# A change to a kernel

A Trainium2 kernel in raw Bass. Each change is traced through the code before it is run; then its result is given, and at the end why.

## The inputs

From the reference program:

~~~python
kernel_name = 'mk_conv_preact_d4_conv_nchw16_r2_52a106'
~~~

The reference program's inputs, by name, type and shape:

~~~text
x: float32 [8, 16, 64, 64]
L0_conv_W: float32 [4, 4, 48, 48, 3, 3]
L0_conv_b: float32 [4, 4, 48]
L1_conv_weight: float32 [16, 16, 3, 3]
L2_conv_base_weight: float32 [16, 16, 9, 9]
L2_conv_spline_weight: float32 [16, 16, 9, 9, 8]
L2_conv_spline_scaler: float32 [16, 16, 9, 9]
L2_conv_bias_weight: float32 [16]
L3_conv_combinator: float32 [16, 144]
L3_conv_bias: float32 [16]
~~~

## The kernel

This version passes the check below. Parts that the changes do not touch are left out, as marked.

~~~python
from contextlib import ExitStack
import numpy as np
import concourse.bass as bass
from concourse import mybir
P = 128
C = 16
YI = 8
YB = 8
WD = 64
HT = 64
PW = WD + 2
PIX = YB * WD
B = 8
X_SPLIT = 5
OUT_SPLIT = 5
RING = 4
HALO = 2 * C
K3 = 3
NG = 3
KC = K3 * C
TAPS = 9
TRIPLE = 3
MAIN_TILES = NG * K3 * NG
TILES = MAIN_TILES + K3 * NG
FSLOTS = 8
BASES = 8
NJ = 2
FEATS = BASES + 1
CB_COLUMNS = 48
HALO_FEATS = 3
EDGE_TILES = HALO_FEATS
RING2 = 6
CHUNK = YB * PW
SLAB = CHUNK + 2 * PW
PIECE = 4 * CHUNK
KSLOT = 8 * CHUNK
SLOTS_K = 2
SLOTS_F = 3
SLOTS_S = 3
SLOTS_O = 4
RIGHT, UP, DOWN = range(3)
GN_EPS = 1e-5
class Count:
    def __init__(self):
        self.base, self.n = 0, 0
    def next(self):
        self.n += 1
        return self.base + self.n
    def enter(self, base):
        self.base, self.n = base, 0
class Cell:
    def __init__(self, k, n_in, outs):
        self.k, self.n_in, self.outs = k, n_in, outs
        self.m = m = len(outs)
        self.ry = {3: 2, 2: 4, 1: 8}[m]
        self.nb = HT // self.ry
        self.rows = m * self.ry * C
# ... lines 58 to 60 left out
        self.chunks = self.nb // YB
        self.kind = f"{n_in}{m}"
        self.pieces = 2 if self.kind == "33" else 1
        self.in_rows = 6 * C if self.kind == "12" else P
        self.dup_at = {"33": 2 * CHUNK, "13": 0, "22": 2 * CHUNK, "21": 2 * CHUNK}.get(self.kind)
def lattice():
    cells = []
    for col in range(4):
        for row in range(4):
            k = col * 4 + row
            n_in = 1 if col == 0 else 2 if row in (0, 3) else 3
            outs = []
            if col < 3:
                outs.append((RIGHT, k + 4, 0))
            elif row == 3:
                outs.append((RIGHT, None, 0))
            if row > 0 and col < 3:
                outs.append((UP, k + 3, 1))
            if row < 3:
                outs.append((DOWN, k + 1, 0 if col == 0 else 1 if row == 2 else 2))
            cells.append(Cell(k, n_in, outs))
    return cells
TERMS = {"33": [(0, 0, 0), (0, 1, 1), (0, 2, 2), (2 * CHUNK, 0, 3), (2 * CHUNK, 2, 4)],
         "13": [(0, 0, 0), (0, 2, 1)],
         "12": [(0, 0, 0), (0, 1, 1), (0, 2, 2)],
         "22": [(0, 0, 0), (0, 1, 1), (0, 2, 2), (2 * CHUNK, 0, 3), (2 * CHUNK, 2, 4)],
         "21": [(g * CHUNK, dx, g * K3 + dx) for g in range(2) for dx in range(K3)]
               + [(2 * CHUNK, 0, 6), (2 * CHUNK, 2, 7)],
         "31": [(g * CHUNK, dx, g * K3 + dx) for g in range(3) for dx in range(K3)]
               + [(3 * CHUNK, dx, 9 + dx) for dx in range(K3)]}
TILES_OF = {"33": 5, "13": 2, "12": 3, "22": 5, "21": 8, "31": 12}
SPLIT = {"33": 4 * CHUNK, "13": 4 * CHUNK, "12": 2 * CHUNK, "22": 4 * CHUNK, "21": 3 * CHUNK, "31": 4 * CHUNK}
W_AT = {5: 0, 9: 0, 6: 960, 10: 960, 0: 1920, 3: 1920, 1: 2688, 2: 3072,
        4: 3456, 8: 3456, 7: 4736, 11: 4736, 13: 6016, 14: 0, 12: 9216, 15: 9216}
WA_SIZE = 9216 + 2 * 8 * P
Z_AT, Z_SIZE = 6016, 3072
def kernel_rows(cell):
    ry = cell.ry
    k16 = C
    for g in range(cell.n_in):
        if cell.kind == "33" and g < 2 or cell.kind == "12":
            for r in range(ry):
                yield g, r, g * 4 * k16 + r * k16, 3, 0, 0, 3, 0
        elif cell.kind in ("33", "13"):
            tile = 3 if cell.kind == "33" else 0
            for r in range(ry):
                yield g, r, r * k16, 3, 0, 0, 1, tile
                yield g, r, 4 * k16 + r * k16, 3, 0, 1, 1, tile
                yield g, r, r * k16, 3, 0, 2, 1, tile + 1
        else:
            base, tile = (g * 4 * k16, 0) if cell.kind == "22" else (0, g * K3)
            for r in range(ry):
                first, last = max(r - 1, 0), min(r + 1, ry - 1)
                yield g, r, base + first * k16, last - first + 1, first - r + 1, 0, 3, tile
            for side, r, ky in ((0, 0, 0), (1, ry - 1, 2)):
                row = g * 2 * k16 + side * k16
                if cell.kind == "31":
                    yield g, r, row, 1, ky, 0, 3, 9
                else:
                    tile_b = 3 if cell.kind == "22" else 6
                    yield g, r, row, 1, ky, 0, 1, tile_b
                    yield g, r, 4 * k16 + row, 1, ky, 1, 1, tile_b
                    yield g, r, row, 1, ky, 2, 1, tile_b + 1
def banded_rows():
    for r in range(YI):
        first, last = max(r - 1, 0), min(r + 1, YI - 1)
        yield r, first * C, last - first + 1, first - r + 1
def input_loads(cell):
    ry, nq = cell.ry, cell.nq
    def halos(g, top, bottom, col):
        if nq > 1:
            yield top, C, col + CHUNK, nq - 1, g, ry - 1, 0, 0
        yield top, C, col, 1, g, YI - 1, 0, -1
        if nq > 1:
            yield bottom, C, col, nq - 1, g, 0, 1, 0
        yield bottom, C, col + (nq - 1) * CHUNK, 1, g, 0, 0, 1
    if cell.kind in ("33", "13", "12"):
        for g in range(cell.n_in):
            row, col = (0, cell.run) if g == 2 else (g * 4 * C, 0)
            yield row + C, ry * C, col, nq, g, 0, 0, 0
            yield from halos(g, row, row + C + ry * C, col)
    else:
        own = 1 if cell.kind == "22" else cell.n_in
        for g in range(cell.n_in):
            if cell.kind == "22":
                yield g * 4 * C, ry * C, 0, nq, g, 0, 0, 0
            else:
# ... lines 148 to 150 left out
def build(nc, x, l0w, l0b, l1w, l2base, l2spline, l2scale, l2bias, l3w, l3bias, consts, out):
    F32, F32R = mybir.dt.float32, mybir.dt.float32r
    ALU, ACT = mybir.AluOpType, mybir.ActivationFunctionType
    cells = lattice()
    NC = len(cells)
    STEPS = NC * B
# ... lines 157 to 160 left out
    for cell in cells:
# ... lines 162 to 169 left out
    TOTP, TOTCH = pieces_before[-1], chunks_before[-1]
    dups_before = [0]
    for cell in cells:
        for b in range(B * cell.pieces):
            dups_before.append(dups_before[-1] + (cell.dup_at is not None))
    def piece_step(i):
        return max(s for s in range(STEPS) if pieces_before[s] <= i)
    def chunks_to(i):
        s = piece_step(i)
        return chunks_before[s] + cells[s // B].chunks * (i - pieces_before[s] + 1) // cells[s // B].pieces
    def piece_slot(i):
        return (i + 2) % SLOTS_F
    T_AT = [TOTP, TOTP + 2 * B, TOTP + 2 * B + EDGE_TILES + FEATS * B]
    O_AT = {1: TOTCH, 3: TOTCH + B}
    TURNS = ["cell0", "cell1"]
    TURN_STEPS = {}
# ... lines 186 to 191 left out
    TURN_AT = {name: n + 1 for n, name in enumerate(TURNS)}
    TP_DMAS = {"circular": 2, "conv": 2, "kan": 2}
    for cell in cells:
# ... lines 195 to 200 left out
    ORDER = [("rows", 0), ("rows", 1)]
    for b in range(B):
        ORDER += [("halo", b)] + ([("rows", b + 2)] if b + 2 < B else [])
    ORDER_AT = {tile: n + 1 for n, tile in enumerate(ORDER)}
    DIN = [nc.dram_tensor(f"lattice_in{cell.k}", (B, cell.n_in * P, SLAB), F32, kind="Internal").ap()
           for cell in cells]
    TP = {f"cell{cell.k}": nc.dram_tensor(f"taps_cell{cell.k}", (2, cell.n_in, KC, K3 * cell.m * C), F32,
                                          kind="Internal").ap() for cell in cells}
    for name, columns in (("circular", KC), ("conv", KC), ("kan", FEATS * KC)):
        TP[name] = nc.dram_tensor(f"taps_{name}", (2, 1, KC, columns), F32, kind="Internal").ap()
    ctx = ExitStack()
    with ctx:
        def sb(name, shape, dt=F32):
            return ctx.enter_context(nc.sbuf_tensor(name, shape, dt))
        def sem(name):
            return ctx.enter_context(nc.semaphore(name))
        X = sb("X", [P, B, PIX])
        S = sb("S", [P, 28 * CHUNK])
        F = sb("F", [P, SLOTS_F * 2 * PIECE], F32R)
        WA = sb("WA", [P, WA_SIZE], F32R)
        W1 = sb("W1", [P, 2, 4, P], F32R)
        W3 = sb("W3", [P, 2, 6, P], F32R)
        KS = sb("KS", [P, 1782])
        RAW = [sb(f"RAW{i}", [NG * C, NG * C * 9]) for i in range(2)]
        RAW_ONE = [sb(f"RAW_ONE{i}", [C, C * 9]) for i in range(2)]
        WT = sb("WT", [KC, 2, TAPS * NG * C], F32R)
        KAN = sb("KAN", [P, FEATS * K3, KC])
        G = sb("G", [P, P])
        CB = sb("CB", [P, CB_COLUMNS])
        IDF = sb("IDF", [NG * C, NG * C])
        BN_IN = sb("BN_IN", [NG * C, C])
        BN_REP = sb("BN_REP", [NG * C, YI, C])
        BIAS = sb("BIAS", [P, NC])
        OB_IN = sb("OB_IN", [2, C])
        OB_REP = sb("OB_REP", [2, YI, C])
        OB = sb("OB", [P, 2])
        STATS = sb("STATS", [P, B, 6])
        MV = sb("MV", [P, B, 2])
        GM = sb("GM", [P, B, 2])
        NV = sb("NV", [P, B])
        VE = sb("VE", [P, B])
        OWN = CB[:, BASES + 5 + YI:BASES + 5 + 2 * YI]
        REP = CB[:, BASES + 5 + 2 * YI:BASES + 5 + 2 * YI + C]
        NHALF = sb("NHALF", [P, B])
        RS = sb("RS", [P, B])
        NBI = sb("NBI", [P, B])
        flat = S[:, :]
        TS = CHUNK
        def carve(k, rows=YB):
            at = int(k * TS)
            return flat[:, at:at + rows * PW].rearrange("p (y w) -> p y w", w=PW)
        KR = flat[:, 0:SLOTS_K * KSLOT].rearrange("p (q f) -> p q f", q=SLOTS_K)
        ST = flat[:, SLOTS_K * KSLOT:28 * TS].rearrange("p (z f) -> p z f", z=SLOTS_S)
        XS = KS[:, 0:SLOTS_S * TS].rearrange("p (z y w) -> p z y w", z=SLOTS_S, w=PW)
        FP = F[:, :].rearrange("p (s a f) -> p s a f", s=SLOTS_F, a=2)
        F8 = F[:, 0:FSLOTS * 2 * TS].rearrange("p (s a y w) -> p s a y w", s=FSLOTS, a=2, w=PW)
        SPARE = F[0:3 * HALO, FSLOTS * 2 * TS:12 * 2 * TS].rearrange("p (a f) -> p a f", a=2)
        HS = flat[:, 0:4 * TS].rearrange("p (a y w) -> p a y w", a=4, w=PW)
        HF = flat[:, 0:4 * TS].rearrange("p (a f) -> p a f", a=4)
        H1 = [carve(r) for r in range(RING)]
        ZERO = carve(4)
        NS = [carve(8), carve(9)]
        NS3 = NS + [carve(5), carve(6)]
        NS1 = [carve(10 + r * (YB + 2) / YB, YB + 2) for r in range(RING)]
        UA = [carve(10 + i) for i in range(3)]
        TA = [carve(13 + i) for i in range(3)]
        TB = [carve(16 + i) for i in range(3)]
        A2 = [carve(19 + i) for i in range(3)]
        B2 = [carve(22 + i) for i in range(3)]
        FT = [carve(25 + i) for i in range(3)]
        def cell_weights(cell):
            n = 2 * TILES_OF[cell.kind] * cell.rows
            return WA[:, W_AT[cell.k]:W_AT[cell.k] + n].rearrange("p (a t m) -> p a t m", a=2, m=cell.rows)
        W2 = WA[:, 0:2 * TILES * P].rearrange("p (a t m) -> p a t m", a=2, m=P)
        PB = [ctx.enter_context(nc.psum_tensor(f"PB{i}", [P, 512], F32)) for i in range(8)]
        OUT_BANK = PB[0:2]
        RING_BANK = PB[3:7]
        BIAS_BANK = PB[0]
        STAT_BANK = PB[2]
        TR_BANK = PB[7]
        RUN = (YB - 1) * PW
# ... lines 282 to 294 left out
        lo_part = sem("lo_part")
# ... lines 296 to 315 left out
        hi_ready = sem("hi_ready")
# ... lines 317 to 336 left out
        XV = X[:, :, :].rearrange("p b (y x) -> p b y x", x=WD)
        def ximg(b):
            return X[:, bass.ds(b, 1), :].rearrange("p a (y x) -> p (a y) x", x=WD)
        def ximg_flat(b):
            return X[:, bass.ds(b, 1), :].rearrange("p a n -> p (a n)")
        def flat2(a):
            return a.rearrange("p y w -> p (y w)")
        def pass_wait(eng, counter):
            eng.sem_inc(counter, 1)
        def raw_view(s):
            cell, q = cells[s // B], s % SLOTS_K
            if cell.kind == "33":
                i = pieces_before[s]
                halves = KR[:, q, :].rearrange("p (t f) -> p t f", t=2)
                return [halves[:, :, h * 2 * TS:(h + 1) * 2 * TS] for h in range(2)]
            return [KR[0:cell.in_rows, q, 0:SPLIT[cell.kind]]]
        def piece_view(s, h, part):
            cell, slot = cells[s // B], piece_slot(pieces_before[s] + h)
            to = FP[0:cell.in_rows, slot, part, 0:SPLIT[cell.kind]]
            return to.rearrange("p (t f) -> p t f", t=2) if cell.kind == "33" else to
        def staged(s):
            return ST[:, s % SLOTS_S, :]
        def tap_dmas(name):
            n_in = TP[name].shape[1]
            rows = KC if name == "kan" else C
            for part in range(2):
                for g in range(n_in):
                    if name == "kan":
                        yield TP[name][part, 0], WT[0:KC, part, :].bitcast(F32)
                        continue
                    columns = TP[name].shape[3]
                    src = WT[g * rows:(g + 1) * rows, part, 0:K3 * columns].bitcast(F32)
                    yield (TP[name][part, g].rearrange("(y c) t -> c y t", c=C),
                           src.rearrange("c (y t) -> c y t", y=K3))
        def spread(to, m, ry, row, rows, r, tile, n_tiles):
            dst = to[row:row + rows, tile:tile + n_tiles, :].bitcast(F32)
            return dst.rearrange("p d (o r c) -> p (d o) r c", r=ry, c=C)[:, :, r, :]
        def taps_of(name, part, g, ky, rows, m, d, n_d):
            src = TP[name][part, g, ky * C:ky * C + rows, d * m * C:(d + n_d) * m * C]
            return src.rearrange("y (q c) -> y q c", c=C)
        def cell_spread(cell):
            to = cell_weights(cell)
            for part in range(2):
                for g, r, row, n_ky, ky, d, n_d, tile in kernel_rows(cell):
                    yield (spread(to[:, part], cell.m, cell.ry, row, n_ky * C, r, tile, n_d),
                           taps_of(f"cell{cell.k}", part, g, ky, n_ky * C, cell.m, d, n_d))
        def single_spread(name, to):
            n_d = FEATS * K3 if name == "kan" else K3
            for part in range(2):
                for r, row, n_ky, ky in banded_rows():
                    yield (spread(to[:, part], 1, YI, row, n_ky * C, r, 0, n_d),
                           taps_of(name, part, 0, ky, n_ky * C, 1, 0, n_d))
                for side, r, ky in ((0, 0, 0), (1, YI - 1, 2)):
                    if name == "circular":
                        for d in range(K3):
                            yield (spread(to[:, part], 1, YI, d * HALO + side * C, C, r, K3, 1),
                                   taps_of(name, part, 0, ky, C, 1, d, 1))
                    elif name == "conv":
                        yield (spread(to[:, part], 1, YI, side * C, C, r, K3, K3),
                               taps_of(name, part, 0, ky, C, 1, 0, K3))
                    else:
                        for t in range(FEATS):
                            yield (spread(to[:, part], 1, YI, t % HALO_FEATS * HALO + side * C, C, r,
                                          MAIN_TILES + t // HALO_FEATS * K3, K3),
                                   taps_of(name, part, 0, ky, C, 1, t * K3, K3))
        def share(n, b, parts):
            b = min(max(b, 0), parts)
            return n * b // parts
        def dma_total(dmas):
            return 16 * len(list(dmas))
# ... lines 407 to 412 left out
        PAIR = 2 * FEATS
        ENTRIES = [(par, t) for par in range(2) for t in range(FEATS)]
        EDGES = [(0, FEATS + t) for t in range(HALO_FEATS)]
        BASES_PER_PAIR = 2 * BASES
        PER = FEATS + 3
        FEAT_LAG, HI_LAG, LO_LAG = 2, 3, 4
        TAIL_AT, UPDATE2_AT, TAIL2_AT, UPDATE_AT = 2, 7, 11, 16
        def halo_part(blk):
            return (slice(0, 3 * HALO), slice(1, WD + 1)) if blk == 1 else (slice(0, HALO), slice(0, PW))
        def image_slice(b):
            return slice(b, b + 1) if isinstance(b, int) else bass.ds(b, 1)
        def sections(eng, lag):
            yield True, 0, range(-EDGE_TILES, PAIR)
            with eng.Fori(1, B // 2) as i:
                yield False, i, range(PAIR)
            if lag:
                yield False, B // 2, range(lag)
        def entry(first, q):
            return EDGES[q + EDGE_TILES] if first and q < 0 else ENTRIES[q % PAIR]
        def bases_to(q):
            tiles = range(0, q + 1) if q >= 0 else range(q + 1, 0)
            n = sum(1 for k in tiles if ENTRIES[k % PAIR][1] < BASES)
            return n if q >= 0 else -n
        def basis_count(first, i, q):
            return i * BASES_PER_PAIR + (EDGE_TILES + (q + 1 if first and q < 0 else bases_to(q)))
        def tile_count(i, q):
            return i * PAIR + (EDGE_TILES + q + 1)
        def halo_tile(par, t):
            if par == 0 or t == 0:
                k = t if par == 0 else HALO_FEATS
                return SPARE[:, :, k * TS:(k + 1) * TS]
            return F8[0:3 * HALO, RING2 + t - 1].rearrange("p a y w -> p a (y w)")
        def tile_part(first, q, part):
            par, t = entry(first, q)
            if t >= FEATS:
                return halo_tile(par, t - FEATS)[:, part].rearrange("p (y w) -> p y w", w=PW)
            return F8[:, q % RING2, part]
        def basis_parts(t):
            return P if t < BASES else (0, 3 * HALO, 3 * HALO, 2 * HALO)[t - BASES]
        LINKS_PER_IMAGE = 5
        PAIR_LINKS = PAIR + 2 * LINKS_PER_IMAGE
        @block.sync
        def _(sp):
# ... lines 456 to 459 left out
            def load_taps(k):
                sp.dma_start(RAW[k % 2][:, :], l0w[k // 4, k % 4].rearrange("o i k d -> o (i k d)"))\
                  .then_inc(raw_loaded[k % 2], 16)
# ... lines 463 to 491 left out
            def halo_block(blk, r):
# ... lines 493 to 502 left out
                for to, source in pieces:
                    sp.dma_start(to, source).then_inc(ring_loaded[r], 16)
            ov = out.rearrange("b c (yb yi) w -> b yi c yb w", yi=YI)
            for b in range(B):
# ... lines 507 to 543 left out
        def _(pool):
# ... lines 545 to 550 left out
            def norm(cols, images, n):
                pool.wait_ge(nv_ready, n)
                pass_wait(pool, passed["pool"])
                pool.tensor_tensor(RS[:, images], VE[:, cols], NHALF[:, cols], ALU.pow).then_inc(pool_norm, 1)
                pool.wait_ge(pool_norm, n)
                pass_wait(pool, passed["pool"])
                pool.tensor_tensor(NBI[:, images], GM[:, cols, 0], RS[:, images], ALU.mult).then_inc(norm_ready, 1)
            def store_taps(name):
                pool.wait_ge(turned_hi, TURN_AT[name])
                pool.wait_ge(turned_lo, TURN_AT[name])
                for dst, src in tap_dmas(name):
                    pool.dma_start(dst, src).then_inc(tp_stored, 16)
            def spread_cell(k, b, parts):
                if b == 0:
                    pool.wait_ge(tp_stored, tp_after[f"cell{k}"])
                dmas = list(cell_spread(cells[k]))
                for dst, src in dmas[share(len(dmas), b, parts):share(len(dmas), b + 1, parts)]:
                    pool.dma_start(dst, src).then_inc(w_loaded[k % 2], 16)
            def spread_single(name, to, loaded, b, parts):
                if b == 0:
                    pool.wait_ge(tp_stored, tp_after[name])
                dmas = list(single_spread(name, to))
                for dst, src in dmas[share(len(dmas), b, parts):share(len(dmas), b + 1, parts)]:
                    pool.dma_start(dst, src).then_inc(loaded, 16)
            def store_outputs(s):
                k, b = divmod(s, B)
                cell = cells[k]
                pool.wait_ge(evac_done, chunks_before[s + 1])
                for o, (_, to, group) in enumerate(cell.outs):
                    if to is None:
                        continue
                    rows = cell.ry * C
                    src = staged(s)[o * rows:(o + 1) * rows, 0:cell.run].rearrange("p (q f) -> p q f", f=CHUNK)
                    dst = DIN[to][b, group * P:(group + 1) * P, PW:PW + CHUNK]
                    dst = dst.rearrange("(q r) f -> r q f", q=cell.nq)
                    pool.dma_start(dst, src).then_inc(image_stored[b], 16)
# ... lines 587 to 592 left out
            SPL = kan_flat[:, o0:o1].rearrange("o (j a n s) -> o j a n s", j=NJ, a=9, n=9)
            SPF = kan_flat[:, o0:o1].rearrange("o (q s) -> o q s", s=BASES)
            SCL = kan_flat[:, o1:o2]
            BAS = kan_flat[:, o2:o3]
            BAV = BAS.rearrange("o (j a n) -> o j a n", j=NJ, a=9)
            SUM = SPF.rearrange("o (j a n) s -> o j a (n s)", j=NJ, a=9)
            TWO = kan_flat[:, o3:o3 + FEATS * 9 * NJ].rearrange("o (q j) -> o q j", j=NJ)
            def load_kan(groups):
                for g in groups:
                    js, rows = slice(g * NJ, (g + 1) * NJ), slice(C * g, C * (g + 1))
                    pool.dma_start(kan_flat[rows, o0:o1],
                                   l2spline[:, js].rearrange("o j a n s -> o (j a n s)")).then_inc(kan_loaded, 16)
                    pool.dma_start(SCL[rows], l2scale[:, js].rearrange("o j a n -> o (j a n)"))\
                        .then_inc(kan_loaded, 16)
                    pool.dma_start(BAS[rows], l2base[:, js].rearrange("o j a n -> o (j a n)")).then_inc(kan_loaded, 16)
            def kan_scale():
                pool.wait_ge(kan_loaded, 3 * 16 * (C // NJ))
                scl = SCL.rearrange("o (q s) -> o q s", s=1).broadcast_to([P, NJ * 81, BASES])
                pool.tensor_tensor(SPF, SPF, scl, ALU.mult).then_inc(pool_step, 1)
            def kan_sum(rows):
                for a in rows:
                    pool.wait_ge(pool_step, 2 * a - 1)
                    pool.tensor_tensor(SUM[:, :, 0], SUM[:, :, 0], SUM[:, :, a], ALU.add).then_inc(pool_step, 1)
                    pool.tensor_tensor(BAV[:, :, 0], BAV[:, :, 0], BAV[:, :, a], ALU.add).then_inc(pool_step, 1)
            def kan_order():
                pool.wait_ge(pool_step, 17)
                n = BASES * 9
                for j in range(NJ):
                    dst = TWO[:, 0:n, j].rearrange("o (s d k) -> o s d k", s=BASES, d=K3)
                    src = SPL[:, j, 0].rearrange("o (k d) s -> o s d k", d=K3)
                    pool.tensor_scalar(dst, src, -1.0 / 6.0, None, ALU.mult)
                    dst = TWO[:, n:n + 9, j].rearrange("o (d k) -> o d k", d=K3)
                    last = pool.tensor_copy(dst, BAV[:, j, 0].rearrange("o (k d) -> o d k", d=K3))
                last.then_inc(pool_step, 1)
            def kan_mask(groups):
                pool.wait_ge(pool_step, 18)
                kan = KAN[:, :, :].rearrange("o q (k c) -> o (q k) c", c=C)
                for g in groups:
                    last = pool.tensor_scalar(kan[:, :, g * NJ:(g + 1) * NJ], TWO, OWN[:, g:g + 1], None, ALU.mult)
                last.then_inc(kan_ready, 1)
            def clear_weights(first, last):
                pool.memset(WA[:, first:last].bitcast(F32), 0.0).then_inc(w_again, 1)
            store_taps("cell0")
            pool.wait_ge(w_clear, 1)
# ... lines 637 to 639 left out
            for b in range(B):
                pool.wait_ge(xn_ready, b + 1)
                pool.dma_start(DIN[0][b, :, PW:PW + CHUNK], flat2(XS[:, b % SLOTS_S])).then_inc(image_stored[b], 16)
            pool.wait_ge(w_clear, 2)
            for s in range(STEPS):
# ... lines 645 to 724 left out
        def basis_act(act, normalise):
            act.wait_ge(out_done, O_AT[3])
            for first, i, tiles in sections(act, HI_LAG):
                for e in tiles:
                    if not i is B // 2:
                        par, t = entry(first, e)
                        if t == 0:
                            if not first:
                                act.wait_ge(feat_ready, tile_count(i, (par - 1) * FEATS - 1))
                            normalise(NS[par][:, :, 1:WD + 1], i * 2 + par, i * 2 + (par + 2 + B)).then_inc(xn_ready, 1)
                            act.wait_ge(xn_ready, i * 2 + (2 * B + par + 1))
                        src, parts = (NS[par], P) if t < FEATS else (ZERO, 3 * HALO)
# ... lines 737 to 768 left out
        def _(act):
# ... lines 770 to 777 left out
            def turned_hi_part(name):
                columns = FEATS * KC if name == "kan" else K3 * TP[name].shape[3]
                rows = KC if name == "kan" else C * TP[name].shape[1]
                n = TURN_AT[name]
                if n > 1:
                    act.wait_ge(tp_stored, tp_after[TURNS[n - 2]])
                act.wait_ge(turned, n)
                act.activation(WT[0:rows, 0, 0:columns], TR_BANK[0:rows, 0:columns], ACT.Copy).then_inc(turned_hi, 1)
            def normalise(dst, b, n):
                act.wait_ge(norm_ready, n)
                return act.activation(dst, ximg(b), ACT.Identity, bias=NBI[:, bass.ds(b, 1)],
                                      scale=RS[:, bass.ds(b, 1)])
            def split_hi(s, h):
                i = pieces_before[s] + h
                if h == 0:
                    act.wait_ge(image_loaded[s % SLOTS_K], 16 * loads_before[s % SLOTS_K][s // SLOTS_K + 1])
                if i >= SLOTS_F:
                    act.wait_ge(out_done, chunks_to(i - SLOTS_F))
                act.activation(piece_view(s, h, 0), raw_view(s)[h], ACT.Copy).then_inc(hi_ready, 1)
            def evacuate(s, chunks):
                k, b = divmod(s, B)
                cell = cells[k]
                to = staged(s)[0:cell.rows].rearrange("p (y w) -> p y w", w=PW)
                for c in chunks:
                    n = chunks_before[s] + c
                    act.wait_ge(out_done, n + 1)
                    act.activation(to[:, c * YB:(c + 1) * YB, 1:WD + 1],
                                   RING_BANK[n % SLOTS_O][0:cell.rows, :].rearrange("p (y x) -> p y x", x=WD),
                                   ACT.Relu, bias=BIAS[0:cell.rows, k:k + 1]).then_inc(evac_done, 1)
# ... lines 807 to 818 left out
            for b in range(B):
                if b >= SLOTS_S:
                    act.wait_ge(image_stored[b - SLOTS_S], 16)
                normalise(XS[:, b % SLOTS_S, :, 1:WD + 1], b, 1).then_inc(xn_ready, 1)
            act.wait_ge(bias_ready, 1)
            split_hi(0, 0)
# ... lines 825 to 841 left out
            def split_rows(blk, b):
# ... lines 843 to 858 left out
                if blk == 1:
# ... lines 860 to 864 left out
                    for row, src in ((0, YB), (YB + 1, 1)):
                        last = act.activation(dst[:, row:row + 1], dst[:, src:src + 1], ACT.Copy)
                last.then_inc(xn_ready, 1)
                act.wait_ge(xn_ready, b + (blk * B + 1))
                act.activation(F8[:, r * 2, 0], dst[:, rows], ACT.Copy).then_inc(hi_ready, 1)
            def split_halo(blk, b):
                r = b % RING
                halo = H1[r] if blk == 1 else HS[:, r]
                loads = B // RING * 2 * K3 + (b // RING + 1) * 2 if blk == 3 else (b // RING + 1) * 2 * K3
                act.wait_ge(ring_loaded[r], loads * 16)
                rows, cols = halo_part(blk)
                act.activation(F8[rows, r * 2 + 1, 0, :, cols], halo[rows, :, cols], ACT.Copy)\
                   .then_inc(hi_ready, 1)
            act.wait_ge(scratch_clear, 1)
            act.wait_ge(added, B - 2)
            for tile, b in ORDER:
                split_rows(1, b) if tile == "rows" else split_halo(1, b)
            basis_act(act, normalise)
            for tile, b in ORDER:
                split_rows(3, b) if tile == "rows" else split_halo(3, b)
        @block.vector
        def _(dve):
            steps = Count()
            nc.vector.memset(WA[:, W_AT[0]:W_AT[2] + 384].bitcast(F32), 0.0)
            nc.vector.memset(WA[:, Z_AT:Z_AT + Z_SIZE].bitcast(F32), 0.0).then_inc(w_clear, 1)
            def turned_lo_part(name):
                columns = FEATS * KC if name == "kan" else K3 * TP[name].shape[3]
                rows = KC if name == "kan" else C * TP[name].shape[1]
                dve.wait_ge(turned_hi, TURN_AT[name])
                nc.vector.tensor_tensor(WT[0:rows, 1, 0:columns], TR_BANK[0:rows, 0:columns],
                                        WT[0:rows, 0, 0:columns].bitcast(F32), ALU.subtract).then_inc(turned_lo, 1)
# ... lines 896 to 902 left out
            pads = ST[:, :, :].rearrange("p z (y w) -> p (z y) w", w=PW)
            for col in (0, WD + 1):
                nc.vector.memset(XS[:, :, :, col:col + 1], 0.0)
                last = nc.vector.memset(pads[:, :, col:col + 1], 0.0)
            last.then_inc(f_clear, 1)
            nc.vector.memset(WA[:, 0:W_AT[0]].bitcast(F32), 0.0)
            nc.vector.memset(WA[:, W_AT[2] + 384:Z_AT].bitcast(F32), 0.0)
            nc.vector.memset(WA[:, W_AT[12]:WA_SIZE].bitcast(F32), 0.0)
            nc.vector.memset(W1[:, :, :, :].bitcast(F32), 0.0)
            nc.vector.memset(W3[:, :, :, :].bitcast(F32), 0.0).then_inc(w_clear, 1)
            turned_lo_part("cell1")
            for b in range(B):
                if b % 4 == 0:
# ... lines 916 to 924 left out
            def squares(cols):
                m, v = MV[:, cols, 0], MV[:, cols, 1]
                nc.vector.tensor_tensor(NV[:, cols], m, m, ALU.mult).then_inc(dve_step, 1)
                dve.wait_ge(dve_step, steps.next())
                nc.vector.scalar_tensor_tensor(v, v, GN_EPS, NV[:, cols], ALU.add, ALU.add).then_inc(mv_ready, 1)
            def group_stats(cols, n):
                dve.wait_ge(group_ready, n)
                g = GM[:, cols, :].rearrange("p b a -> p (b a)")
                nc.vector.tensor_scalar(g, STAT_BANK[:, 2 * cols.start:2 * cols.stop], -1.0, None, ALU.mult)\
                    .then_inc(dve_step, 1)
                dve.wait_ge(dve_step, steps.next())
                m, v = GM[:, cols, 0], GM[:, cols, 1]
                nc.vector.tensor_tensor(NV[:, cols], m, m, ALU.mult).then_inc(dve_step, 1)
                dve.wait_ge(dve_step, steps.next())
                nc.vector.scalar_tensor_tensor(VE[:, cols], NV[:, cols], -1.0, v, ALU.mult, ALU.subtract)\
                    .then_inc(nv_ready, 1)
            def image_stats(b, par):
                nc.vector.bn_stats(STATS[:, par], ximg_flat(b)).then_inc(dve_step, 1)
                dve.wait_ge(dve_step, steps.next())
                pass_wait(dve, passed["dve"])
                nc.vector.bn_aggr(MV[:, par], STATS[:, par]).then_inc(dve_step, 1)
                dve.wait_ge(dve_step, steps.next())
                squares(slice(par, par + 1))
            squares(slice(0, B))
            group_stats(slice(0, B), 1)
            dve.wait_ge(bias_done, 1)
            bank = BIAS_BANK[:, 0:NG * C].rearrange("p (a r g) -> p a r g", a=4, r=4)
            bias = BIAS[:, :].rearrange("p (a r) -> p a r", a=4)
            for g in range(NG):
                rows = slice(32 * g, 32 * (g + 1))
                nc.vector.tensor_copy(bias[rows, 0:3, 1:3], bank[rows, 0:3, 1:3, g])
            for r, groups in ((0, (RIGHT, DOWN)), (3, (RIGHT, UP))):
                for o, g in enumerate(groups):
                    rows = slice(64 * o, 64 * (o + 1))
                    nc.vector.tensor_copy(bias[rows, 0:3, r], bank[rows, 0:3, r, g])
            nc.vector.tensor_copy(bias[:, 3, 0:3], bank[:, 3, 0:3, DOWN])
            nc.vector.tensor_copy(bias[:, 3, 3:4], bank[:, 3, 3:4, RIGHT])
            nc.vector.tensor_copy(OB[:, :], BIAS_BANK[:, 64:66]).then_inc(bias_ready, 1)
            def split_lo(s):
                for h in range(cells[s // B].pieces):
                    dve.wait_ge(hi_ready, pieces_before[s] + h + 1)
                    cell, i = cells[s // B], pieces_before[s] + h
                    last = nc.vector.tensor_tensor(piece_view(s, h, 1), raw_view(s)[h],
                                                   piece_view(s, h, 0).bitcast(F32), ALU.subtract)
                    if cell.dup_at is not None:
                        first, end = cell.dup_at, SPLIT[cell.kind]
                        last.then_inc(lo_part, 1)
                        dve.wait_ge(lo_part, dups_before[i] + 1)
                        last = nc.vector.tensor_copy(FP[4 * C:P, piece_slot(i), :, first:end - 1],
                                                     FP[0:4 * C, piece_slot(i), :, first + 1:end])
                    last.then_inc(lo_ready, 1)
            def tail(b, par, blk):
                dve.wait_ge(norm_ready, b + (1 + blk * B))
                group_stats(slice(par, par + 1), b + (2 + blk * B))
            split_lo(0)
            for s in range(STEPS):
# ... lines 981 to 985 left out
                if k == NC - 1:
                    dve.wait_ge(evac_done, chunks_before[s + 1])
                    result = staged(s)[:, 0:TS].rearrange("p (y w) -> p y w", w=PW)
                    nc.vector.tensor_tensor(ximg(b), ximg(b), result[:, :, 1:WD + 1], ALU.add).then_inc(added, 1)
                    dve.wait_ge(added, b + 1)
                    pass_wait(dve, passed["dve"])
# ... lines 992 to 995 left out
            def split_rows(blk, b):
                r = b % RING
                src = NS1[r][:, 1:YB + 1] if blk == 1 else NS3[r]
                dve.wait_ge(hi_ready, T_AT[blk - 1] + ORDER_AT["rows", b])
                nc.vector.tensor_tensor(F8[:, r * 2, 1], src, F8[:, r * 2, 0].bitcast(F32), ALU.subtract)\
                    .then_inc(lo_ready, 1)
            def split_halo(blk, b):
                r = b % RING
                halo = H1[r] if blk == 1 else HS[:, r]
                dve.wait_ge(hi_ready, T_AT[blk - 1] + ORDER_AT["halo", b])
                rows, cols = halo_part(blk)
                nc.vector.tensor_tensor(F8[rows, r * 2 + 1, 1, :, cols], halo[rows, :, cols],
                                        F8[rows, r * 2 + 1, 0, :, cols].bitcast(F32), ALU.subtract)\
                    .then_inc(lo_ready, 1)
# ... lines 1010 to 1028 left out
                if tile == "rows":
# ... lines 1030 to 1100 left out
                if tile == "rows":
# ... lines 1102 to 1111 left out
        def _(pe):
            pe.wait_ge(const_loaded, 6 * 16)
            def group_means(par, n):
                pe.wait_ge(nv_ready, n - 1)
                pe.wait_ge(mv_ready, n)
                nc.tensor.matmul(STAT_BANK[:, 2 * par:2 * par + 2], G[:, :], MV[:, par, :],
                                 start=True, stop=True).then_inc(group_ready, 1)
            def turn(name):
                n = TURN_AT[name]
                if n > 1:
                    pe.wait_ge(turned_lo, n - 1)
                if name == "kan":
                    pe.wait_ge(kan_ready, 2)
                    for q in range(FEATS * K3):
                        last = nc.tensor.matmul(TR_BANK[0:KC, q * C:(q + 1) * C], KAN[:, q, :], REP,
                                                start=True, stop=True)
                elif name in ("circular", "conv"):
                    pe.wait_ge(single_loaded, 32)
                    raw = RAW_ONE[0][:, :].rearrange("o (c t) -> o t c", t=TAPS) if name == "circular" \
                        else RAW_ONE[1][:, :].rearrange("o (t c) -> o t c", t=TAPS)
                    for q in range(TAPS):
                        tap = TAPS - 1 - q if name == "circular" else q
                        last = nc.tensor.matmul(TR_BANK[0:C, q * C:(q + 1) * C], raw[:, tap, :], IDF[0:C, 0:C],
                                                start=True, stop=True)
                else:
                    k = int(name[4:])
                    cell = cells[k]
                    pe.wait_ge(raw_loaded[k % 2], 16 * (k // 2 + 1))
                    raw = RAW[k % 2][:, :].rearrange("o (i t) -> o t i", t=TAPS)
                    groups = [g for g, _, _ in cell.outs]
                    step = groups[1] - groups[0] if cell.m > 1 else 1
                    pick = IDF[:, :].rearrange("o (g c) -> o g c", c=C)[:, groups[0]:groups[-1] + 1:step]
                    co, rows = cell.m * C, cell.n_in * C
                    for q in range(TAPS):
                        last = nc.tensor.matmul(TR_BANK[0:rows, q * co:(q + 1) * co], raw[:, q, 0:rows], pick,
                                                start=True, stop=True)
                last.then_inc(turned, 1)
            ALL_DX = range(K3)
            PRODUCTS = ((0, 0), (0, 1), (1, 0))
            def convolve(bank, weights, terms, open_, close):
                todo = [(tile + i, slot, rows, dx, wp, fp) for tile, slot, rows, shifts in terms
                        for i, dx in enumerate(shifts) for wp, fp in PRODUCTS]
                for n, (tile, slot, rows, dx, wp, fp) in enumerate(todo):
                    if isinstance(slot, int):
                        moving = F8[0:rows, slot, fp]
                    else:
                        moving = slot[:, fp].rearrange("p (y w) -> p y w", w=PW)
                    last = nc.tensor.matmul(bank[:, :].rearrange("p (y x) -> p y x", x=WD),
                                            weights[0:rows, wp, tile, :], moving[:, :, dx:dx + WD],
                                            start=open_ and n == 0, stop=close and n == len(todo) - 1)
                return last
            def cell_step(s):
                k, b = divmod(s, B)
                cell = cells[k]
                weights = cell_weights(cell)
                if b == 0:
                    pe.wait_ge(w_loaded[k % 2], w_after[k])
                per_piece = cell.chunks // cell.pieces
                for h in range(cell.pieces):
                    i = pieces_before[s] + h
                    pe.wait_ge(hi_ready, i + 1)
                    pe.wait_ge(lo_ready, i + 1)
                    for c in range(per_piece):
                        n = chunks_before[s] + h * per_piece + c
                        if n >= SLOTS_O:
                            pe.wait_ge(evac_done, n - SLOTS_O + 1)
                        bank = RING_BANK[n % SLOTS_O][0:cell.rows, :].rearrange("p (y x) -> p y x", x=WD)
                        todo = [(at, dx, tile, wp, fp) for at, dx, tile in TERMS[cell.kind] for wp, fp in PRODUCTS]
                        for j, (at, dx, tile, wp, fp) in enumerate(todo):
                            rows = 6 * C if cell.kind == "12" or cell.kind == "31" and tile >= 9 else P
                            moving = FP[0:rows, piece_slot(i), fp, at + c * TS:at + (c + 1) * TS]
                            moving = moving.rearrange("p (y w) -> p y w", w=PW)
                            last = nc.tensor.matmul(bank, weights[0:rows, wp, tile, :], moving[:, :, dx:dx + WD],
                                                    start=j == 0, stop=j == len(todo) - 1)
                        last.then_inc(out_done, 1)
            turn("cell0")
            pe.wait_ge(bias_rep, 1)
            nc.tensor.matmul(BIAS_BANK[:, 0:NG * C], BN_REP[:, :, :].rearrange("k y c -> k (y c)"), IDF[:, :],
                             start=True, stop=True)
            nc.tensor.matmul(BIAS_BANK[:, 64:66], OB_REP[:, :, :].rearrange("k y c -> k (y c)"), IDF[0:2, 0:2],
                             start=True, stop=True).then_inc(bias_done, 1)
            turn("cell1")
            pe.wait_ge(mv_ready, 1)
            nc.tensor.matmul(STAT_BANK[:, 0:2 * B], G[:, :], MV[:, :, :].rearrange("p b a -> p (b a)"),
                             start=True, stop=True).then_inc(group_ready, 1)
            for s in range(STEPS):
# ... lines 1198 to 1204 left out
            def block_step(blk, b):
                par, slot = b % 2, b % RING * 2
                pe.wait_ge(hi_ready, T_AT[blk - 1] + ORDER_AT["halo", b])
                pe.wait_ge(lo_ready, T_AT[blk - 1] + ORDER_AT["halo", b])
                halo = (K3, slot + 1, 3 * HALO, (1,)) if blk == 1 else (K3, slot + 1, HALO, ALL_DX)
                convolve(OUT_BANK[par], W1 if blk == 1 else W3, [(0, slot, P, ALL_DX), halo], True, True)\
                    .then_inc(out_done, 1)
# ... lines 1212 to 1222 left out
            for first, i, tiles in sections(pe, 0):
                for q in tiles:
# ... lines 1225 to 1233 left out
                    if t == FEATS - 1:
                        for h in range(HALO_FEATS):
                            for k in range(q - t + HALO_FEATS * h, q - t + HALO_FEATS * (h + 1)):
                                pe.wait_ge(halo_rows[k % RING2], i * (PAIR // RING2 * 32) + (k // RING2 + 1) * 32)
                            term = (MAIN_TILES + h * K3, halo_tile(par, h), 3 * HALO, ALL_DX)
                            convolve(OUT_BANK[par], W2, [term], False, h == HALO_FEATS - 1).then_inc(tile_used, 1)
                    if q == 4 and not first:
                        group_means(1, i * 2 + (1 + 2 * B))
# ... lines 1242 to 1251 left out
_INS = ["x", "L0_conv_W", "L0_conv_b", "L1_conv_weight", "L2_conv_base_weight", "L2_conv_spline_weight",
# ... lines 1253 to 1259 left out
    at = P + NG * C
# ... lines 1261 to 1264 left out
    for side in range(2):
# ... lines 1266 to 1273 left out
    ky, k_c = np.arange(KC) // C, np.arange(KC) % C
# ... lines 1275 to 1277 left out
    rows = np.arange(3 * HALO)
# ... lines 1279 to 1283 left out
def kernel(**inputs):
# ... lines 1285 to 1288 left out
    for name in _INS:
        a = np.ascontiguousarray(inputs[name])
        arrays[f"in_{name}"] = a
        args.append(nc.dram_tensor(f"in_{name}", a.shape, mybir.dt.from_np(a.dtype), kind="ExternalInput").ap())
    consts = shape_constants()
    arrays["in_consts"] = consts
    args.append(nc.dram_tensor("in_consts", consts.shape, mybir.dt.float32, kind="ExternalInput").ap())
    out = nc.dram_tensor("out_0", (B, C, YI * YB, WD), mybir.dt.float32, kind="ExternalOutput").ap()
# ... lines 1297 to 1300 left out
~~~

## The check

Each version is built for the chip and then run in the instruction-level simulator with its race detector on. The run must end, and the outputs must be finite and agree with the reference within bounds. A version can fail by a data race, a semaphore race, a deadlock, NaN or inf, wrong values, a read of memory that it has not written, or a refusal by the build. The simulator fills memory that was never written with NaN and refuses most reads of bytes that still belong to an earlier tile.

## Change 1, to the kernel above

~~~diff
--- before.py
+++ after.py
@@ -80,47 +80,58 @@
                 outs.append((DOWN, k + 1, 0 if col == 0 else 1 if row == 2 else 2))
             cells.append(Cell(k, n_in, outs))
     return cells
-TERMS = {"33": [(0, 0, 0), (0, 1, 1), (0, 2, 2), (2 * CHUNK, 0, 3), (2 * CHUNK, 2, 4)],
-         "13": [(0, 0, 0), (0, 2, 1)],
-         "12": [(0, 0, 0), (0, 1, 1), (0, 2, 2)],
-         "22": [(0, 0, 0), (0, 1, 1), (0, 2, 2), (2 * CHUNK, 0, 3), (2 * CHUNK, 2, 4)],
-         "21": [(g * CHUNK, dx, g * K3 + dx) for g in range(2) for dx in range(K3)]
-               + [(2 * CHUNK, 0, 6), (2 * CHUNK, 2, 7)],
-         "31": [(g * CHUNK, dx, g * K3 + dx) for g in range(3) for dx in range(K3)]
-               + [(3 * CHUNK, dx, 9 + dx) for dx in range(K3)]}
-TILES_OF = {"33": 5, "13": 2, "12": 3, "22": 5, "21": 8, "31": 12}
+def plain_terms(at, dx, hi, lo):
+    return [(at, dx, hi, 0), (at, dx, hi, 1), (at, dx, lo, 0)]
+def packed_terms(at, hi, lo):
+    return [(at, dx, hi + dx, 1) for dx in range(K3)] + [(at, 1, lo, 0), (at, 2, lo + 1, 0)]
+def own_terms(n, lo):
+    return [term for g in range(n) for dx in range(K3)
+            for term in plain_terms(g * CHUNK, dx, g * K3 + dx, lo + g * K3 + dx)]
+TERMS = {"33": own_terms(1, 3) + packed_terms(2 * CHUNK, 6, 9),
+         "13": packed_terms(0, 0, 3),
+         "12": own_terms(1, 3),
+         "22": own_terms(1, 3) + packed_terms(2 * CHUNK, 6, 9),
+         "21": own_terms(2, 6) + packed_terms(2 * CHUNK, 12, 15),
+         "31": own_terms(3, 12) + [term for dx in range(K3) for term in plain_terms(3 * CHUNK, dx, 9 + dx, 21 + dx)]}
+TILES_OF = {"33": 11, "13": 5, "12": 6, "22": 11, "21": 17, "31": 24}
+OWN_LO = {"33": 3, "12": 3, "22": 3, "21": 6, "31": 12}
+PACKED_AT = {"33": (6, 9), "13": (0, 3), "22": (6, 9), "21": (12, 15)}
 SPLIT = {"33": 4 * CHUNK, "13": 4 * CHUNK, "12": 2 * CHUNK, "22": 4 * CHUNK, "21": 3 * CHUNK, "31": 4 * CHUNK}
-W_AT = {5: 0, 9: 0, 6: 960, 10: 960, 0: 1920, 3: 1920, 1: 2688, 2: 3072,
-        4: 3456, 8: 3456, 7: 4736, 11: 4736, 13: 6016, 14: 0, 12: 9216, 15: 9216}
-WA_SIZE = 9216 + 2 * 8 * P
-Z_AT, Z_SIZE = 6016, 3072
+W_AT = {5: 0, 9: 0, 6: 1056, 10: 1056, 0: 2112, 3: 2112, 1: 2880, 2: 3360,
+        4: 3840, 8: 3840, 7: 5248, 11: 5248, 13: 6656, 14: 0, 12: 9728, 15: 9728}
+WA_SIZE = 9728 + 17 * P
+Z_AT, Z_SIZE = 6656, 3072
+def packed_rows(cell, row, n_ky, ky, g, r):
+    hi, lo = PACKED_AT[cell.kind]
+    yield 0, g, r, row, n_ky, ky, 0, K3, hi
+    yield 0, g, r, 4 * C + row, n_ky, ky, 0, K3, hi
+    yield 1, g, r, row, n_ky, ky, 1, 1, lo
+    yield 1, g, r, 4 * C + row, n_ky, ky, 0, 1, lo
+    yield 1, g, r, row, n_ky, ky, 2, 1, lo + 1
 def kernel_rows(cell):
-    ry = cell.ry
-    k16 = C
+    ry, kind = cell.ry, cell.kind
     for g in range(cell.n_in):
-        if cell.kind == "33" and g < 2 or cell.kind == "12":
+        if kind == "33" and g < 2 or kind == "12":
+            for part in range(2):
+                for r in range(ry):
+                    yield part, g, r, g * 4 * C + r * C, 3, 0, 0, K3, part * OWN_LO[kind]
+        elif kind in ("33", "13"):
             for r in range(ry):
-                yield g, r, g * 4 * k16 + r * k16, 3, 0, 0, 3, 0
-        elif cell.kind in ("33", "13"):
-            tile = 3 if cell.kind == "33" else 0
-            for r in range(ry):
-                yield g, r, r * k16, 3, 0, 0, 1, tile
-                yield g, r, 4 * k16 + r * k16, 3, 0, 1, 1, tile
-                yield g, r, r * k16, 3, 0, 2, 1, tile + 1
+                yield from packed_rows(cell, r * C, 3, 0, g, r)
         else:
-            base, tile = (g * 4 * k16, 0) if cell.kind == "22" else (0, g * K3)
-            for r in range(ry):
-                first, last = max(r - 1, 0), min(r + 1, ry - 1)
-                yield g, r, base + first * k16, last - first + 1, first - r + 1, 0, 3, tile
+            base, tile = (g * 4 * C, 0) if kind == "22" else (0, g * K3)
+            for part in range(2):
+                for r in range(ry):
+                    first, last = max(r - 1, 0), min(r + 1, ry - 1)
+                    yield (part, g, r, base + first * C, last - first + 1, first - r + 1, 0, K3,
+                           tile + part * OWN_LO[kind])
             for side, r, ky in ((0, 0, 0), (1, ry - 1, 2)):
-                row = g * 2 * k16 + side * k16
-                if cell.kind == "31":
-                    yield g, r, row, 1, ky, 0, 3, 9
+                row = g * 2 * C + side * C
+                if kind == "31":
+                    for part in range(2):
+                        yield part, g, r, row, 1, ky, 0, K3, 9 + part * OWN_LO[kind]
                 else:
-                    tile_b = 3 if cell.kind == "22" else 6
-                    yield g, r, row, 1, ky, 0, 1, tile_b
-                    yield g, r, 4 * k16 + row, 1, ky, 1, 1, tile_b
-                    yield g, r, row, 1, ky, 2, 1, tile_b + 1
+                    yield from packed_rows(cell, row, 1, ky, g, r)
 def banded_rows():
     for r in range(YI):
         first, last = max(r - 1, 0), min(r + 1, YI - 1)
@@ -269,8 +280,8 @@
         B2 = [carve(22 + i) for i in range(3)]
         FT = [carve(25 + i) for i in range(3)]
         def cell_weights(cell):
-            n = 2 * TILES_OF[cell.kind] * cell.rows
-            return WA[:, W_AT[cell.k]:W_AT[cell.k] + n].rearrange("p (a t m) -> p a t m", a=2, m=cell.rows)
+            n = TILES_OF[cell.kind] * cell.rows
+            return WA[:, W_AT[cell.k]:W_AT[cell.k] + n].rearrange("p (t m) -> p t m", m=cell.rows)
         W2 = WA[:, 0:2 * TILES * P].rearrange("p (a t m) -> p a t m", a=2, m=P)
         PB = [ctx.enter_context(nc.psum_tensor(f"PB{i}", [P, 512], F32)) for i in range(8)]
         OUT_BANK = PB[0:2]
@@ -376,10 +387,9 @@
             return src.rearrange("y (q c) -> y q c", c=C)
         def cell_spread(cell):
             to = cell_weights(cell)
-            for part in range(2):
-                for g, r, row, n_ky, ky, d, n_d, tile in kernel_rows(cell):
-                    yield (spread(to[:, part], cell.m, cell.ry, row, n_ky * C, r, tile, n_d),
-                           taps_of(f"cell{cell.k}", part, g, ky, n_ky * C, cell.m, d, n_d))
+            for part, g, r, row, n_ky, ky, d, n_d, tile in kernel_rows(cell):
+                yield (spread(to, cell.m, cell.ry, row, n_ky * C, r, tile, n_d),
+                       taps_of(f"cell{cell.k}", part, g, ky, n_ky * C, cell.m, d, n_d))
         def single_spread(name, to):
             n_d = FEATS * K3 if name == "kan" else K3
             for part in range(2):
@@ -885,7 +895,7 @@
         @block.vector
         def _(dve):
             steps = Count()
-            nc.vector.memset(WA[:, W_AT[0]:W_AT[2] + 384].bitcast(F32), 0.0)
+            nc.vector.memset(WA[:, W_AT[0]:W_AT[2] + 480].bitcast(F32), 0.0)
             nc.vector.memset(WA[:, Z_AT:Z_AT + Z_SIZE].bitcast(F32), 0.0).then_inc(w_clear, 1)
             def turned_lo_part(name):
                 columns = FEATS * KC if name == "kan" else K3 * TP[name].shape[3]
@@ -906,7 +916,7 @@
                 last = nc.vector.memset(pads[:, :, col:col + 1], 0.0)
             last.then_inc(f_clear, 1)
             nc.vector.memset(WA[:, 0:W_AT[0]].bitcast(F32), 0.0)
-            nc.vector.memset(WA[:, W_AT[2] + 384:Z_AT].bitcast(F32), 0.0)
+            nc.vector.memset(WA[:, W_AT[2] + 480:Z_AT].bitcast(F32), 0.0)
             nc.vector.memset(WA[:, W_AT[12]:WA_SIZE].bitcast(F32), 0.0)
             nc.vector.memset(W1[:, :, :, :].bitcast(F32), 0.0)
             nc.vector.memset(W3[:, :, :, :].bitcast(F32), 0.0).then_inc(w_clear, 1)
@@ -970,8 +980,10 @@
                         first, end = cell.dup_at, SPLIT[cell.kind]
                         last.then_inc(lo_part, 1)
                         dve.wait_ge(lo_part, dups_before[i] + 1)
-                        last = nc.vector.tensor_copy(FP[4 * C:P, piece_slot(i), :, first:end - 1],
-                                                     FP[0:4 * C, piece_slot(i), :, first + 1:end])
+                        nc.vector.tensor_copy(FP[4 * C:P, piece_slot(i), 0, first + 1:end],
+                                              FP[0:4 * C, piece_slot(i), 0, first:end - 1])
+                        last = nc.vector.tensor_copy(FP[4 * C:P, piece_slot(i), 1, first:end],
+                                                     FP[0:4 * C, piece_slot(i), 0, first:end])
                     last.then_inc(lo_ready, 1)
             def tail(b, par, blk):
                 dve.wait_ge(norm_ready, b + (1 + blk * B))
@@ -1176,12 +1188,12 @@
                         if n >= SLOTS_O:
                             pe.wait_ge(evac_done, n - SLOTS_O + 1)
                         bank = RING_BANK[n % SLOTS_O][0:cell.rows, :].rearrange("p (y x) -> p y x", x=WD)
-                        todo = [(at, dx, tile, wp, fp) for at, dx, tile in TERMS[cell.kind] for wp, fp in PRODUCTS]
-                        for j, (at, dx, tile, wp, fp) in enumerate(todo):
-                            rows = 6 * C if cell.kind == "12" or cell.kind == "31" and tile >= 9 else P
+                        todo = TERMS[cell.kind]
+                        for j, (at, dx, tile, fp) in enumerate(todo):
+                            rows = 6 * C if cell.kind == "12" or cell.kind == "31" and at == 3 * CHUNK else P
                             moving = FP[0:rows, piece_slot(i), fp, at + c * TS:at + (c + 1) * TS]
                             moving = moving.rearrange("p (y w) -> p y w", w=PW)
-                            last = nc.tensor.matmul(bank, weights[0:rows, wp, tile, :], moving[:, :, dx:dx + WD],
+                            last = nc.tensor.matmul(bank, weights[0:rows, tile, :], moving[:, :, dx:dx + WD],
                                                     start=j == 0, stop=j == len(todo) - 1)
                         last.then_inc(out_done, 1)
             turn("cell0")
~~~

### Trace

1. Hunks in order.
- TERMS, TILES_OF, W_AT, WA_SIZE, Z_AT, `packed_rows`, `kernel_rows`: terms become (at, dx, tile, fp), hi and lo weights share one tile axis, and WA grows from 11264 to 11904 columns.
- `cell_weights`: the view is [p, t, m], with n = TILES_OF × rows.
- `cell_spread`: the part comes from `kernel_rows`. The DMA count on `w_loaded` changes.
- Two DVE memsets on WA: the boundary moves from `W_AT[2] + 384` to `+ 480`.
- `split_lo`: one dup copy becomes two, both writing FP partitions 64 to 127.
- `cell_step`: new `todo`, new `rows` test, new weight index.

2. Do the weight regions fit? Rows are 96 for m=3 and 128 otherwise.
- "33" (cells 5, 6, 9, 10): 11×96 = 1056, at 0 and 1056, ending at 2112.
- "12" (cells 0, 3): 6×128 = 768, 2112 to 2880.
- "13" (cells 1, 2): 5×96 = 480, 2880 to 3360 to 3840.
- "22" (cells 4, 7, 8, 11): 11×128 = 1408, 3840 to 5248 to 6656.
- "31" (cells 13, 14): 24×128 = 3072, cell 13 at 6656 to 9728, cell 14 at 0 to 3072.
- "21" (cells 12, 15): 17×128 = 2176, 9728 to 11904 = WA_SIZE.

The live regions do not overlap. W2 needs 2×36×128 = 9216 columns, which fits.

3. Initial zeroing. The first memset covers 2112 to 3840 and Z covers 6656 to 9728. The later ones cover 0 to 2112, 3840 to 6656 and 9728 to 11904. Together they tile WA with no gap.

4. Does SBUF still fit? Bytes per partition, with CHUNK = 528:
- X 16384, S 59136, F 50688, WA 47616, W1 4096, W3 6144, KS 7128.
- RAW 3456, RAW_ONE 1152, WT 3456, KAN 5184.
- G 512, CB 192, IDF 192, BN_IN 64, BN_REP 512, BIAS 64, OB_IN 64, OB_REP 512, OB 8.
- STATS 192, MV 64, GM 64, five of 32 = 160.

Running totals: 191192, 204440, 206560, 207040. The Trainium skill, page "SBUF — State Buffer", gives 224 KiB less 16 KiB of scratch, about 208 KiB. About 5.8 KiB is left, so it fits.

5. Is the packed arithmetic right? After the dup, in the packed region:
- fp=1 holds lo on partitions 0 to 63 and hi on 64 to 127.
- fp=0 holds hi on 0 to 63, and hi shifted on 64 to 127 (upper[j] = hi[j−1]).

Terms `(at, dx, hi + dx, 1)` meet W_hi[dx] on both halves, giving W_hi·lo + W_hi·hi. Term `(at, 1, lo, 0)` has lower weights W_lo[1] on hi[x+1] and upper weights W_lo[0] on upper[x+1] = hi[x]. Term `(at, 2, lo + 1, 0)` has lower W_lo[2] on hi[x+2] and upper weights left at zero. All three products are present for each tap.

The column `first` of upper fp=0 is not copied. Windows with dx 1 and 2 never reach it, and `split_hi` writes it anyway since in_rows is P for these kinds. The highest tile indices are 10, 4, 5, 16 and 23, each one below TILES_OF.

For "31", `at == 3 * CHUNK` selects the halo terms. Own terms have at = 0, 528, 1056, so they keep P rows. The halo tiles 9 to 11 and 21 to 23 match `9 + part * OWN_LO`. For "21", own hi tiles are 0 to 5 and lo tiles 6 to 11, as spread.

6. Shared regions. Cells 5/9, 6/10, 4/8, 7/11 and 12/15 share a kind, so their nonzero patterns coincide when m and ry agree. Cells 0/3 are both "12". Cell 14 at 0 to 3072 now overlaps cell 1 (2880 to 3360), as it did before (2688 to 3072). Its clearing, and the clearing before W2, are `clear_weights` calls in lines 645 to 724, which are left out. W2 ends at 9216, inside the range of cell 13 in both layouts. `w_after` is also left out; `dma_total` counts the generator's DMAs.

7. First new copy: it reads FP[0:64, slot, 0, first:end−1] and writes FP[64:128, slot, 0, first+1:end]. The read is of ScalarE's hi data, ordered by `dve.wait_ge(hi_ready, ...)`. The write overwrites upper hi, which the subtract read, and `dve.wait_ge(lo_part, dups_before[i] + 1)` orders that.

8. Second new copy: it reads FP[0:64, slot, 0, first:end] and writes FP[64:128, slot, 1, first:end]. The subtract wrote those bytes earlier, and the `lo_part` wait covers that write. Do the two copies touch common bytes with nothing between them? Both read lower fp=0. They write fp=0 and fp=1 of the upper half, which are PIECE columns apart. Neither reads what the other writes, so no hazard lies between them.

9. Does PE see the first copy finished? Only the second carries `then_inc(lo_ready, 1)`, and PE waits `lo_ready >= i + 1` before reading upper fp=0. The Trainium skill, page "PSUM — Partial Sum Buffer", states that the VectorE queue is strict FIFO and that an increment attached to an engine instruction fires on its completion. The page "VectorE: DVE Perf Modes" warns that an unheld next op may start early and that read-after-write on the same engine is unsafe. No such read exists here. The increment comes at the end of a later copy of 1056 to 2112 elements in the same in-order pipe, so the first copy precedes it.

10. Overlap inside one copy. The two-port warning concerns output overlapping input. Source partitions 0 to 63 and destination 64 to 127 are disjoint. Each copy has one SBUF input, float32r on both sides, so the two-input quadrant hang does not apply.

11. Slot reuse. At i=3 ScalarE waits `out_done >= chunks_to(0)` before rewriting slot 2. PE's matmuls of piece 0 followed `lo_ready`, so both copies precede the rewrite. The count on `lo_ready` stays at one per piece, that on `lo_part` at one per piece with a `dup_at`, and `out_done` at one per chunk.

12. New DMA shapes. The hi DMAs of `packed_rows` for "13" at r=1 write rows 16 to 63 and 80 to 127 over three tiles. The source `taps_of` gives 48 × 9 × 16 against a destination of 48 × (3·3) × 16. For "22" halos the rows are 0, 16, 32, 48 plus 64, with a maximum of 127. DMAs of one cell write distinct r columns, distinct rows or distinct tiles. For "31" the count stays at 2×3×(8+2) = 60. For "33" it goes from 20 to 18, and for "21" from 56 to 52.

13. Forecast. The layout, the zeroing, the space and the products close. The riskiest new access is PE's read of the first copy's output under the second copy's `then_inc(lo_ready, 1)`, closed by VectorE's FIFO order and `pe.wait_ge(lo_ready, i + 1)`. The remaining doubt is the extent of the unprinted `clear_weights` calls, on which no finding rests. The version should pass.

Verdict before the run: it passes the check (chance of passing: 77 in 100).

### Result

The version passed the check. It also gave the right result on a Trainium2 chip.

## Why change 1 passed

A near version failed with a data race:

~~~text
RaceCondition: Single-core race (core 0)
WRITE(F) without proper synchronization with prior op READ(F) which is DVE instruction #72, but this WRITE is only synchronized with DVE instructions through #69.
Prior Instruction I-5726 : DVE TensorTensor wait:S[hi_ready]>=9 out=[dt.float32r@F_set+6336:[[12672, 128], [1, 2112]]] in=[dt.float32@S_set:[[14784, 128], [1, 2112]], dt.float32@F_set+4224:[[12672, 128], [1, 2112]]] op=AluOpType.subtract  update:S[lo_part]++1
Current Instruction I-5727 : DVE TensorCopy out=[dt.float32r@F_set+815233:[[12672, 64], [1, 2111]]] in=[dt.float32r@F_set+4224:[[12672, 64], [1, 2111]]] 
~~~

From that version to this one:

~~~diff
--- before.py
+++ after.py
@@ -980,7 +980,7 @@
                         first, end = cell.dup_at, SPLIT[cell.kind]
                         last.then_inc(lo_part, 1)
+                        dve.wait_ge(lo_part, dups_before[i] + 1)
                         nc.vector.tensor_copy(FP[4 * C:P, piece_slot(i), 0, first + 1:end],
                                               FP[0:4 * C, piece_slot(i), 0, first:end - 1])
-                        dve.wait_ge(lo_part, dups_before[i] + 1)
                         last = nc.vector.tensor_copy(FP[4 * C:P, piece_slot(i), 1, first:end],
                                                      FP[0:4 * C, piece_slot(i), 0, first:end])
~~~

The most exposed place is the first new copy in `split_lo`. It writes `FP[4 * C:P, piece_slot(i), 0, first + 1:end]`, the upper half of the hi part, and the subtract just before it reads those bytes through `piece_view(s, h, 0)`. The old single copy stood behind `dve.wait_ge(lo_part, dups_before[i] + 1)`, and this version keeps that wait ahead of both copies.

The near version put the wait between the copies. The message names the pair. I-5726 is the subtract, reading `F_set+4224` on 128 partitions, 2112 columns. I-5727 writes `F_set+815233` = 64×12672 + 4224 + 1: partition 64, slot 1, part 0, column 1, 2111 columns. `hi_ready>=9` makes it piece 8, slot (8+2)%3 = 1, cell 1, kind "13" with `dup_at` 0.

The rule behind the message: between two VectorE instructions, a write needs a wait or an explicit drain after an earlier read of the same bytes, and queue order does not count. The Trainium skill, page "VectorE: DVE Perf Modes", measures stale data for same-engine read-after-write and does not cover write-after-read. Harm from the near version on a chip is not run.

The trace in hindsight. Step 7 decided it: it saw that the first copy overwrites upper hi, which the subtract reads, and closed it with the `lo_part` wait. Steps 6, 9 and 11 contain false details, none deciding. Step 6 puts the end of W2, 9216, inside cell 13's range in both layouts, but in the old layout cell 13 ran from 6016 to 9088, so this holds only in the new one. Step 9 gives the later copy as 1056 to 2112 elements, but for kind "21" it runs from 2×528 to 3×528, which is 528 elements. Step 11 argues from the copies of piece 0, but piece 0 belongs to cell 0, kind "12", which has no `dup_at` and no copies; the argument first applies to piece 8, whose slot is rewritten at i=11. Step 13 ranked PE's read under `lo_ready` as riskiest, while the near version's fault lay at step 7's place. Step 9 rested on queue order plus completion of the later copy; the race detector accepted it and the chip result was right. Step 6 rested on left-out lines (`clear_weights` calls, `w_after`). The pass settles that the clearing and the DMA counts suit the new offsets for these inputs.

To carry over. When an added VectorE copy overwrites bytes that the preceding VectorE instruction reads or writes, check that the wait on that instruction's semaphore stands before the first such copy, not only before the last.
